# A change to a kernel

A Trainium2 kernel in raw Bass. Each change is traced through the code before it is run; then its result is given, and at the end why.

## The inputs

From the reference program:

~~~python
kernel_name = 'mk_xattn_ffn_d2_seqx_r8_44d623'
~~~

The reference program's inputs, by name, type and shape:

~~~text
x: float32 [32, 128, 128]
ctx_1024: float32 [32, 120, 128]
L0_xattn_fm_w: float32 [8, 8]
L0_xattn_fm_b: float32 [8]
L0_xattn_fc_w: float32 [128, 256]
L0_xattn_fc_b: float32 [128]
L0_ffn_w_red: float32 [128, 16]
L0_ffn_wg: float32 [8, 16]
L0_ffn_w1: float32 [8, 128, 512]
L0_ffn_b1: float32 [8, 512]
L0_ffn_w2: float32 [8, 512, 128]
L0_ffn_b2: float32 [8, 128]
L1_xattn_ln_g: float32 [128]
L1_xattn_ln_b: float32 [128]
L1_xattn_cln_g: float32 [128]
L1_xattn_cln_b: float32 [128]
L1_xattn_Wq: float32 [128, 1024]
L1_xattn_Wkv: float32 [128, 128]
L1_xattn_Wo: float32 [1024, 128]
L1_xattn_Wff1: float32 [128, 1024]
L1_xattn_Wff2: float32 [512, 128]
L1_ffn_router_w: float32 [8, 128]
L1_ffn_w1: float32 [8, 128, 512]
L1_ffn_w2: float32 [8, 512, 128]
~~~

## The kernel

This version passes the check below. Parts that the changes do not touch are left out, as marked.

~~~python
from contextlib import ExitStack
import concourse.bass as bass
# ... lines 3 to 8 stand in the diff
ACT = mybir.ActivationFunctionType
AX = mybir.AxisListType.X
B = 32
S = 128
D = 128
C = 120
H = 16
E = 8
F = 512
FC = F // 128
G = 4
# ... lines 20 to 25 stand in the diff
REGION = B * S + 128
DUMMY = E * REGION
PADS = E + E - 1
NT0 = B + E - 1
NT1 = 2 * B + E - 1
# ... lines 31 to 34 left out
K_EOFF = K_IOTA8 + E
K_PART = K_EOFF + E
K_TILE = K_PART + 1
# ... lines 38 to 44 stand in the diff
    eng.wait_ge(sem, n)
def steps(eng, begin, first, last, end, unroll, body):
# ... lines 47 to 53 left out
def alone(eng, tick, *waits):
    if all(isinstance(n, int) for _, n in waits):
        for sem, n in waits:
            reached(eng, sem, n)
        return
    for sem, n in waits:
        reached(eng, sem, n)
    eng.sem_inc(tick[eng.engine.name], 1)
def at_step(i, n):
    return isinstance(i, int) and i == n
def inside(i, shift, n=B):
    return not isinstance(i, int) or 0 <= i + shift < n
def build(nc, A):
    ctx = ExitStack()
    with ctx:
        def sb(name, shape, dt=F32):
            return ctx.enter_context(nc.sbuf_tensor(name, shape, dt))
        def sem(name):
            return ctx.enter_context(nc.semaphore(name))
        bank = [ctx.enter_context(nc.psum_tensor(f"bank{n}", [128, 512], F32)) for n in range(8)]
        xs = [nc.dram_tensor(f"sorted{n}", (DUMMY + (E - 1) * 128, PITCH), F32, kind="Internal").ap() for n in range(2)]
        ys = [nc.dram_tensor(f"expert_out{n}", ((1 + n) * B * S + PADS * 128, D), F32, kind="Internal").ap()
              for n in range(2)]
        cst = sb("cst", [128, K_N])
        x = sb("x_sb", [S, B, D])
        cx = sb("cx", [C, B, D])
# ... lines 80 to 82 left out
        vbias = sb("vbias", [128, 128])
        fcw = sb("fcw", [128, 2, D])
        fcb = sb("fcb", [128, D])
        wred = sb("wred", [16, D])
        wg = sb("wg", [E, 16])
        wgn = sb("wgn", [E, 16])
        wgT = sb("wgT", [16, E])
# ... lines 90 to 101 stand in the diff
        wo = sb("wo", [128, 8, D])
        wf1 = sb("wf1", [D, 2, F])
        wf2 = sb("wf2", [128, FC, D])
        lnp = sb("lnp", [D, 4])
        identb = sb("identb", [128, 128], BF16)
        trib = sb("trib", [128, 128], BF16)
        oneb = sb("oneb", [128, 128], BF16)
        sel0 = sb("sel0", [128, 4, G * C], BF16)
        sel1 = sb("sel1", [128, 8, C], BF16)
        ident = cst[:, K_ID:K_ID + 128]
        base = sb("base", [128, E])
# ... lines 113 to 122 stand in the diff
        mvc = sb("mvc", [128, 2, 2])
# ... lines 124 to 135 left out
        vz = sb("vz", [128, 128])
# ... lines 137 to 139 left out
        mx = sb("mx", [128, 128], BF16)
        mT = sb("mT", [128, 128], BF16)
        PT = sb("PT", [C, 4, 512])
        rec = sb("rec", [128, H])
        on = sb("on", [128, 1024])
# ... lines 145 to 153 left out
        hot = sb("hot", [128, 3, E], BF16)
        pos = sb("pos", [128, E])
        junk = sb("junk", [128, 8])
        junk2 = sb("junk2", [128, 8])
        slf = sb("slf", [128, 2])
        negm = sb("negm", [128, 1])
# ... lines 160 to 173 stand in the diff
        made_z = sem("made_z")
        with nc.Block() as block:
            @block.sync
            def _(sp):
# ... lines 178 to 205 stand in the diff
                v.tensor_copy(oneb[:], cst[:, K_ONE:K_ONE + 128]).then_inc(made, 1)
                for j in range(4):
                    v.tensor_scalar(sel0[:, j, :], cst[:, K_SEL0:K_SEL0 + G * C], cst[:, K_QUART + j:K_QUART + j + 1],
# ... lines 209 to 243 stand in the diff
            chain = sems["chain"]
            K = sems["K"]
# ... lines 246 to 290 left out
        (xr_stat, xr_rstd, xr_norm, tr_done, tr_out, lg_done, rk_done, chain, gexp) = (sem("a_" + n) for n in (
            "xr_stat", "xr_rstd", "xr_norm", "tr_done", "tr_out", "lg_done", "rk_done", "chain", "gexp"))
        scat = [sem(f"a_scat{p}") for p in range(2)]
# ... lines 294 to 300 stand in the diff
                def body(i, p):
# ... lines 302 to 340 left out
                    if inside(i, 2):
# ... lines 342 to 344 left out
                        pe.transpose(bank[4][:, 0:128], xn[:, p, :], ident)
                        pe.transpose(bank[4][:, 128:128 + C], cn[:, p, :], ident[0:C, 0:C]).then_inc(tf_done, 1)
# ... lines 347 to 352 stand in the diff
                        for c in range(2):
                            mm = pe.matmul(bank[1][:, 0:D], oT[:, 128 * c:128 * c + 128], fcw[:, c, :],
                                           start=(c == 0), stop=(c == 1))
# ... lines 356 to 365 stand in the diff
                        for j in range(4):
                            reached(pe, p_exp, 4 * i + j + 1)
# ... lines 368 to 449 left out
            def _(v):
                def body(i, p):
# ... lines 452 to 460 left out
                    if inside(i, -2):
# ... lines 462 to 464 left out
                        v.tensor_scalar(xr[:, p, 0, 0:D], x[:, bass.ds(i - 2, 1), :].rearrange("p b d -> p (b d)"),
                                        mv1[:, p, 0:1], rst[:, p, 1:2], ALU.subtract, ALU.mult).then_inc(xr_norm, 1)
                    if inside(i, 3):
                        if at_step(i, -3):
# ... lines 469 to 474 stand in the diff
                        alone(v, tick, (x_stat, 2 * (i + 3) + 1))
                        v.bn_aggr(mv[:, q, :], st6[:, 0, :]).then_inc(x_stat, 1)
                    if inside(i, -2):
# ... lines 478 to 513 stand in the diff
            def _(pool):
                def body(i, p):
# ... lines 516 to 520 left out
                    if inside(i, 3):
# ... lines 522 to 527 stand in the diff
                            "p b d -> p (b d)")).then_inc(c_copy, 1)
                        alone(pool, tick, (x_stat, 2 * (i + 3) + 2), (x_norm, i + 2))
# ... lines 530 to 535 stand in the diff
                                           fcb[:], ALU.add).then_inc(xpb_done, 1)
                    if inside(i, -1):
                        alone(pool, tick, (xr_stat, 2 * i))
                        pool.tensor_scalar(rstt[:, 1:2], mv1[:, q, 1:2], EPS, None, ALU.add).then_inc(xr_rstd, 1)
                        pool.wait_ge(xr_rstd, 2 * i - 1)
                        pool.tensor_tensor(rst[:, q, 1:2], rstt[:, 1:2], halves[:, 0:1], ALU.pow).then_inc(xr_rstd, 1)
                    if inside(i, -2):
                        alone(pool, tick, (xr_norm, i - 1))
                        pool.tensor_copy(xr[:, p, 0, D:ROW].bitcast(U32),
                                         cst[:, bass.ds(K_BACK + 2 * (i - 2), 1)]).then_inc(back0, 1)
# ... lines 546 to 548 left out
                steps(pool, -3, 5, 28, B + 1, 2, body)
# ... lines 550 to 557 stand in the diff
                    count = [0]
                    def step(ins):
                        count[0] += 1
# ... lines 561 to 592 stand in the diff
                    else:
                        v.wait_ge(ge, 1)
# ... lines 595 to 623 stand in the diff
            last = NT - 3
# ... lines 625 to 634 stand in the diff
                    def load(t, k):
                        r = sp.value_load(rtab[0:1, bass.ds(t, 1)], min_val=0, max_val=DUMMY + (E - 2) * 128)
                        reached(sp, t_done, t - 3)
                        reached(sp, back_out, t - 3)
                        sp.dma_start(xt[:, k, :], xs[layer][bass.ds(r, 128), 0:ROW]).then_inc(x_in[k], 16)
                    def body(t, k):
                        if at_step(t, -2):
                            load(0, 0)
                            load(1, 1)
                        if inside(t, 4, NT):
                            load(t + 4, k)
                    steps(sp, -2, 5, last - 4, NT, 4, body)
                @block.gpsimd
                def _(pool):
# ... lines 649 to 662 left out
                    for k in range(4):
                        pool.wait_ge(y_out[k], 16 * len(range(k, NT, 4)))
                @block.tensor
                def _(pe):
                    def body(t, k):
                        p = k % 2
# ... lines 669 to 701 stand in the diff
                    def body(t, k):
                        p = k % 2
# ... lines 704 to 749 stand in the diff
        y_in = [sem(f"b_y_in{p}") for p in range(2)]
        (x2_done, x_stat, c_stat, x_rstd, x_norm, c_norm, tf_done, tf_out, q_done, q_out, kv_done, kv_out,
         q_cast) = (sem("b_" + n) for n in (
# ... lines 753 to 760 left out
        (xr_stat, xr_rstd, xr_norm, xr_copy, tr_done, tr_out, lg_done, rk_done, chain) = (sem("b_" + n) for n in (
            "xr_stat", "xr_rstd", "xr_norm", "xr_copy", "tr_done", "tr_out", "lg_done", "rk_done", "chain"))
        K1 = 13
        ROUTE1 = dict(logits=bank[7][:, 0:E], ranks=bank[7][:, 128:128 + E],
                      totals=bank[7][:, 256:256 + E], chain=chain, K=K1)
        with nc.Block() as block:
            @block.sync
            def _(sp):
# ... lines 769 to 779 stand in the diff
                def body(i, p):
# ... lines 781 to 901 left out
            def _(act):
                def body(i, p):
# ... lines 904 to 931 left out
                    if inside(i, 2):
                        act.wait_ge(q_done, 2 * i + 5)
                        act.activation(qf[:, p, 0:512], bank[4][:, :], ACT.Copy).then_inc(q_out, 1)
                        act.wait_ge(kv_done, i + 3)
# ... lines 936 to 943 stand in the diff
            def _(v):
# ... lines 945 to 1031 left out
            def _(pool):
                def body(i, p):
                    q = 1 - p
                    if inside(i, -2):
                        alone(pool, tick, (xr_stat, 2 * (i - 1)))
# ... lines 1037 to 1042 stand in the diff
                        pool.tensor_copy(qb[:, 0, 0:512], qf[:, q, 0:512]).then_inc(q_cast, 1)
# ... lines 1044 to 1062 left out
                                                    xr[:, p, n, :], None).then_inc(scat2[p], 16)
# ... lines 1064 to 1072 stand in the diff
            def load(eng, n, y, row0):
                src = ys[1][row0 + n * CH * S:row0 + (n + 1) * CH * S, :]
                eng.dma_start(y[:, n * CH:(n + 1) * CH, :],
                              src.rearrange("(b s) d -> s b d", s=S)).then_inc(y_in[n], 16)
            @block.scalar
            def _(act):
                for n in range(B // CH):
                    load(act, n, y2, B * S)
            @block.vector
            def _(v):
                for n in range(B // CH):
                    v.wait_ge(y_in[n], 32)
                    for b in range(n * CH, (n + 1) * CH):
                        v.scalar_tensor_tensor(out=x[:, b, :], in0=y1[:, b, :], scalar=gate[:, 0, b:b + 1],
                                               in1=x[:, b, :], op0=ALU.mult, op1=ALU.add).then_inc(first, 1)
                    v.wait_ge(first, (n + 1) * CH)
                    for b in range(n * CH, (n + 1) * CH):
                        v.scalar_tensor_tensor(out=x[:, b, :], in0=y2[:, b, :], scalar=gate[:, 1, b:b + 1],
                                               in1=x[:, b, :], op0=ALU.mult, op1=ALU.add).then_inc(second, 1)
            @block.sync
            def _(sp):
                for n in range(B // CH):
                    load(sp, n, y1, 0)
                for n in range(B // CH):
                    sp.wait_ge(second, (n + 1) * CH)
                    sp.dma_start(A["out"][:, n * CH:(n + 1) * CH, :],
                                 x[:, n * CH:(n + 1) * CH, :]).then_inc(o_store, 16)
                sp.wait_ge(o_store, 16 * (B // CH))
def shape_constants(np):
# ... lines 1102 to 1115 left out
    k[:, K_TILE:K_TILE + NT1 + 1] = np.arange(NT1 + 1)
# ... lines 1117 to 1122 stand in the diff
           L1_xattn_cln_b, L1_xattn_Wq, L1_xattn_Wkv, L1_xattn_Wo, L1_xattn_Wff1, L1_xattn_Wff2,
# ... lines 1124 to 1131 left out
    for h in range(H):
        g, j = divmod(h, 4)
        for s in range(2):
# ... lines 1135 to 1150 stand in the diff
         for k, a in arrays.items()}
    A["out"] = nc.dram_tensor("out_x", (S, B, D), F32, kind="ExternalOutput").ap()
# ... lines 1153 to 1155 left out
~~~

## The check

Each version is built for the chip and then run in the instruction-level simulator with its race detector on. The run must end, and the outputs must be finite and agree with the reference within bounds. A version can fail by a data race, a semaphore race, a deadlock, NaN or inf, wrong values, a read of memory that it has not written, or a refusal by the build. The simulator fills memory that was never written with NaN and refuses most reads of bytes that still belong to an earlier tile.

## Change 1, to the kernel above

~~~diff
--- before.py
+++ after.py
@@ -3,6 +3,7 @@
 from concourse import mybir
 F32 = mybir.dt.float32
 BF16 = mybir.dt.bfloat16
+F16 = mybir.dt.float16
 U32 = mybir.dt.uint32
 I32 = mybir.dt.int32
 ALU = mybir.AluOpType
@@ -20,6 +21,7 @@
 HD0 = 8
 HD1 = 64
 EPS = 1e-5
+FIRST_X = 7
 OFF = -200.0
 ROW = D + 1
 PITCH = 144
@@ -38,7 +40,9 @@
 K_QUART = K_TILE + NT1 + 1
 K_BACK = K_QUART + 4
 K_PAD = K_BACK + 2 * B
-K_N = K_PAD + 2 * PADS
+K_HOT = K_PAD + 2 * PADS
+K_N = K_HOT + E
+WCH = 2 * E * F // B
 def reached(eng, sem, n):
     if isinstance(n, int) and n <= 0:
         return
@@ -90,12 +94,13 @@
         wsq = sb("wsq", [E, 4])
         halves = sb("halves", [128, 2])
         router = [sb(f"router{n}", [D, E]) for n in range(2)]
-        w1 = sb("w1", [D, E, F])
-        w2 = sb("w2", [128, E, FC, D])
-        shared = sb("shared", [128, E * F])
-        kz = shared[:, 0:2 * 4 * G * C].rearrange("p (s j c) -> p s j c", s=2, j=4)
-        b1 = shared[:].rearrange("p (e f) -> p e f", e=E)
-        b2 = sb("b2", [128, E, D])
+        w_hi = sb("w_hi", [128, 2 * E * F], F16)
+        w_lo = sb("w_lo", [128, 2 * E * F], F16)
+        w_new = sb("w_new", [128, 2, WCH])
+        bias = sb("bias", [64, F + D])
+        bias_hl = sb("bias_hl", [64, F + D], F16)
+        hotrow = sb("hotrow", [64, E, 128], F16)
+        kz = sb("kz", [128, 2, 4, G * C])
         wq = sb("wq", [D, 1024])
         wk2 = sb("wk2", [D, 2, HD1])
         wv1 = sb("wv1", [D, HD1])
@@ -113,10 +118,11 @@
         slotp = sb("slotp", [128, 2, 2], U32)
         gsum = sb("gsum", [128, B])
         gate = sb("gate", [128, 2, B])
-        padidx = sb("padidx", [128, E], U32)
+        padrow = sb("padrow", [1, E], I32)
         tcnt = sb("tcnt", [128, 4, E])
         tint = sb("tint", [128, E], I32)
         trow = sb("trow", [1, 3, NT1])
+        trow8 = sb("trow8", [1, NT1, E])
         etab = sb("etab", [1, NT1 + 8], I32)
         rtab = sb("rtab", [1, NT1 + 8], I32)
         mv = sb("mv", [128, 2, 2])
@@ -160,14 +166,17 @@
         yg = sb("yg", [128, 2, D])
         xt = sb("xt", [128, 4, ROW])
         back = sb("back", [128, 4], U32)
-        xtT = sb("xtT", [128, 2, 128])
-        hb = sb("hb", [128, 2, F])
+        xt_hi = sb("xt_hi", [128, 2, 128], F16)
+        xt_lo = sb("xt_lo", [128, 2, 128], F16)
         hg = sb("hg", [128, 2, F])
-        hT = sb("hT", [128, 2, F])
+        hg_hi = sb("hg_hi", [128, 2, F], F16)
+        hg_lo = sb("hg_lo", [128, 2, F], F16)
         yo = sb("yo", [128, 4, D])
-        ld_cst, ld_x0, ld_x, ld_w0, ld_moe0 = (sem(n) for n in ("ld_cst", "ld_x0", "ld_x", "ld_w0", "ld_moe0"))
-        ld_w1, ld_moe1 = sem("ld_w1"), sem("ld_moe1")
+        ld_cst, ld_x0, ld_x, ld_w0 = (sem(n) for n in ("ld_cst", "ld_x0", "ld_x", "ld_w0"))
+        ld_w1 = sem("ld_w1")
         made = sem("made")
+        made_b = sem("made_b")
+        ld_wg, ld_x1, ld_bias, bias_done = sem("ld_wg"), sem("ld_x1"), sem("ld_bias"), sem("bias_done")
         tick = {"DVE": sem("tick_vector"), "Pool": sem("tick_gpsimd")}
         made_p = sem("made_p")
         made_t = sem("made_t")
@@ -178,28 +187,29 @@
                 sp.dma_start(cst[:], A["cst"]).then_inc(ld_cst, 16)
                 sp.dma_start(x[:, 0:2, :], A["x"][:, 0:2, :]).then_inc(ld_x0, 16)
                 sp.dma_start(cx[:, 0:2, :], A["cx"][:, 0:2, :]).then_inc(ld_x0, 16)
-                sp.dma_start(x[:, 2:B, :], A["x"][:, 2:B, :]).then_inc(ld_x, 16)
-                sp.dma_start(cx[:, 2:B, :], A["cx"][:, 2:B, :]).then_inc(ld_x, 16)
-                sp.dma_start(w1[:], A["w1_0"]).then_inc(ld_moe0, 16)
-                sp.dma_start(w2[:], A["w2_0"]).then_inc(ld_moe0, 16)
-                sp.dma_start(b2[:], A["b2"].partition_broadcast(128)).then_inc(ld_moe0, 16)
             @block.scalar
             def _(act):
+                act.dma_start(wg[:], A["wg"]).then_inc(ld_wg, 16)
                 for dst, src in ((wz[:], A["wz"]), (zbias[:], A["zb"]), (vbias[:], A["vb"].partition_broadcast(128)),
-                                 (fcw[:], A["fcw"]), (fcb[:], A["fcb"].partition_broadcast(128)),
-                                 (wred[:], A["wred"]), (wg[:], A["wg"])):
+                                 (wred[:], A["wred"]), (fcw[:], A["fcw"]), (fcb[:], A["fcb"].partition_broadcast(128))):
                     act.dma_start(dst, src).then_inc(ld_w0, 16)
-                for dst, src in ((wq[:], A["wq"]), (wk2[:, 0, :], A["wk"]), (wk2[:, 1, :], A["wk"]), (wv1[:], A["wv"]),
-                                 (wo[:], A["wo"]), (wf1[:], A["wf1"]), (wf2[:], A["wf2"]), (lnp[:], A["lnp"]),
-                                 (router[1][:], A["router"])):
-                    act.dma_start(dst, src).then_inc(ld_w1, 16)
             @block.vector
             def _(v):
                 v.memset(mx[:], 0.0).then_inc(made, 1)
+                v.memset(bias[:], 0.0).then_inc(made_b, 1)
                 v.memset(halves[:, 0:1], -0.5).then_inc(made, 1)
                 v.memset(halves[:, 1:2], 0.5).then_inc(made, 1)
                 v.memset(v0[:, :, :, 16:17], 1.0).then_inc(made, 1)
                 v.memset(v1[:, :, HD1:HD1 + 1], 1.0).then_inc(made, 1)
+                v.wait_ge(ld_wg, 16)
+                v.tensor_tensor_reduce(wgn[:], wg[:], wg[:], 1.0, 0.0, ALU.mult, ALU.add,
+                                       wsq[:, 0:1]).then_inc(made, 1)
+                v.wait_ge(made_p, 1)
+                v.tensor_scalar(wsq[:, 2:3], wsq[:, 1:2], 1e-4, None, ALU.max).then_inc(made, 1)
+                v.wait_ge(made, 7)
+                v.reciprocal(wsq[:, 3:4], wsq[:, 2:3]).then_inc(made, 1)
+                v.wait_ge(made, 8)
+                v.tensor_scalar(wgn[:], wg[:], wsq[:, 3:4], None, ALU.mult).then_inc(made, 1)
                 v.wait_ge(ld_cst, 16)
                 v.tensor_copy(identb[:], ident).then_inc(made, 1)
                 v.tensor_copy(trib[:], cst[:, K_TRI:K_TRI + 128]).then_inc(made, 1)
@@ -209,35 +219,31 @@
                                     None, ALU.mult).then_inc(made, 1)
                 v.tensor_copy(sel1[:].rearrange("p a b -> p (a b)"), cst[:, K_SEL1:K_SEL1 + 8 * C]).then_inc(made, 1)
                 v.tensor_copy(base[:], cst[:, K_EOFF:K_EOFF + E]).then_inc(made, 1)
-                v.wait_ge(ld_w0, 112)
+                v.wait_ge(made_t, 1)
+                v.tensor_copy(wgT[:], bank[0][0:16, 0:E]).then_inc(made, 1)
+                v.wait_ge(ld_w0, 96)
+                v.tensor_copy(hotrow[:], cst[0:64, K_HOT:K_HOT + E].rearrange("p (e o) -> p e o", o=1).broadcast_to(
+                    [64, E, 128])).then_inc(made_b, 1)
                 v.tensor_tensor(wz[:].rearrange("p g c -> p (g c)"), wz[:].rearrange("p g c -> p (g c)"),
                                 cst[:, K_SIGN:K_SIGN + 512], ALU.mult).then_inc(made, 1)
                 v.tensor_tensor(zbias[:], zbias[:], cst[:, K_SCOL:K_SCOL + 1], ALU.mult).then_inc(made, 1)
-                v.wait_ge(made, 16)
+                v.wait_ge(made, 21)
                 v.tensor_copy(wv0[:].rearrange("p (g j e) -> p g j e", g=G, j=4),
                               wz[:].rearrange("p g (j e) -> p g j e", j=4)[:, :, :, 0:HD0]).then_inc(made, 1)
-                v.tensor_tensor_reduce(wgn[:], wg[:], wg[:], 1.0, 0.0, ALU.mult, ALU.add,
-                                       wsq[:, 0:1]).then_inc(made, 1)
-                v.wait_ge(made_p, 1)
-                v.tensor_scalar(wsq[:, 2:3], wsq[:, 1:2], 1e-4, None, ALU.max).then_inc(made, 1)
-                v.wait_ge(made, 19)
-                v.reciprocal(wsq[:, 3:4], wsq[:, 2:3]).then_inc(made, 1)
-                v.wait_ge(made, 20)
-                v.tensor_scalar(wgn[:], wg[:], wsq[:, 3:4], None, ALU.mult).then_inc(made, 1)
-                v.wait_ge(made_t, 1)
-                v.tensor_copy(wgT[:], bank[0][0:16, 0:E]).then_inc(made, 1)
                 v.wait_ge(made_t, 2)
                 v.tensor_copy(router[0][:], bank[1][:, 0:E]).then_inc(made, 1)
             @block.gpsimd
             def _(pool):
-                pool.memset(kz, 0.0).then_inc(made_z, 1)
-                pool.wait_ge(made, 18)
+                pool.wait_ge(made, 6)
                 pool.tensor_tensor(wsq[:, 1:2], wsq[:, 0:1], halves[0:E, 1:2], ALU.pow).then_inc(made_p, 1)
+                pool.memset(kz[:], 0.0).then_inc(made_z, 1)
             @block.tensor
             def _(pe):
-                pe.wait_ge(made, 21)
+                pe.wait_ge(made, 9)
+                pe.wait_ge(ld_cst, 16)
                 pe.transpose(bank[0][0:16, 0:E], wgn[:], ident[0:E, 0:E]).then_inc(made_t, 1)
-                pe.wait_ge(made, 22)
+                pe.wait_ge(ld_w0, 96)
+                pe.wait_ge(made, 19)
                 pe.matmul(bank[1][:, 0:E], wred[:], wgT[:], start=True, stop=True).then_inc(made_t, 1)
         def route(layer, v, p, b, sems, part):
             logits, ranks, totals = sems["logits"], sems["ranks"], sems["totals"]
@@ -294,7 +300,37 @@
         c_copy = sem("a_c_copy")
         back0, back1 = sem("a_back"), sem("b_back")
         ROUTE0 = dict(logits=bank[0][:, 0:E], ranks=bank[2][:, 0:E], totals=bank[2][:, 64:64 + E], chain=chain, K=10)
+        w_in = [[sem(f"w{layer}_in{p}") for p in range(2)] for layer in range(2)]
+        w_split = [sem(f"w{layer}_split") for layer in range(2)]
+        def load_weights(eng, layer):
+            def load(n, p):
+                reached(eng, w_split[layer], 3 * (n - 1))
+                eng.dma_start(w_new[:, p, :], A[f"w12_{layer}"][:, bass.ds(n * WCH, WCH)]).then_inc(w_in[layer][p], 16)
+            load(0, 0)
+            load(1, 1)
+            with eng.Fori(2, B - 1, 2) as n:
+                load(n, 0)
+                load(n + 1, 1)
+        def split_weights(pool, layer, n, p):
+            alone(pool, tick, (w_in[layer][p], 8 * (n - p) + 16))
+            part = bass.ds(n * WCH, WCH)
+            pool.tensor_copy(w_hi[:, part], w_new[:, p, :]).then_inc(w_split[layer], 1)
+            alone(pool, tick, (w_split[layer], 3 * n + 1))
+            pool.tensor_tensor(w_lo[:, part], w_new[:, p, :], w_hi[:, part], ALU.subtract).then_inc(w_split[layer], 2)
         with nc.Block() as block:
+            @block.sync
+            def _(sp):
+                for b0, b1_, ready in ((2, FIRST_X, ld_x1), (FIRST_X, B, ld_x)):
+                    sp.dma_start(x[:, b0:b1_, :], A["x"][:, b0:b1_, :]).then_inc(ready, 16)
+                    sp.dma_start(cx[:, b0:b1_, :], A["cx"][:, b0:b1_, :]).then_inc(ready, 16)
+                for row in (0, 32):
+                    sp.dma_start(bias[row:row + E, 0:F], A["b1"]).then_inc(ld_bias, 16)
+                    sp.dma_start(bias[row:row + E, F:F + D], A["b2"]).then_inc(ld_bias, 16)
+                for dst, src in ((wq[:], A["wq"]), (wk2[:, 0, :], A["wk"]), (wk2[:, 1, :], A["wk"]), (wv1[:], A["wv"]),
+                                 (wo[:], A["wo"]), (wf1[:], A["wf1"]), (wf2[:], A["wf2"]), (lnp[:], A["lnp"]),
+                                 (router[1][:], A["router"])):
+                    sp.dma_start(dst, src).then_inc(ld_w1, 16)
+                load_weights(sp, 0)
             @block.tensor
             def _(pe):
                 mtp = bank[3][:, 0:64].bitcast(BF16)
@@ -347,6 +383,12 @@
                     if inside(i, 0):
                         pv(1)
                         st(3)
+                    if inside(i, -2):
+                        pe.wait_ge(chain, 10 * (i - 2) + 6)
+                        if inside(i, 0):
+                            pe.wait_ge(p_exp, 4 * i + 3)
+                        pe.matmul(ROUTE0["ranks"], trib[:], hot[:, 0, :], start=True, stop=True)
+                        pe.matmul(ROUTE0["totals"], oneb[:], hot[:, 0, :], start=True, stop=True).then_inc(rk_done, 1)
                     if inside(i, -1):
                         pe.wait_ge(ot_out, i)
                         reached(pe, x1_done, i - 1)
@@ -356,10 +398,6 @@
                         mm.then_inc(fc_done, 1)
                     if inside(i, 0):
                         pv(2)
-                    if inside(i, -2):
-                        pe.wait_ge(chain, 10 * (i - 2) + 6)
-                        pe.matmul(ROUTE0["ranks"], trib[:], hot[:, 0, :], start=True, stop=True)
-                        pe.matmul(ROUTE0["totals"], oneb[:], hot[:, 0, :], start=True, stop=True).then_inc(rk_done, 1)
                     if inside(i, 1):
                         pe.wait_ge(q_cast, i + 2)
                         pe.wait_ge(k_exp, 5 * i + 6)
@@ -469,6 +507,8 @@
                             v.wait_ge(ld_x0, 32)
                             v.wait_ge(made, 23)
                         elif at_step(i, -1):
+                            v.wait_ge(ld_x1, 32)
+                        elif at_step(i, FIRST_X - 3):
                             v.wait_ge(ld_x, 32)
                         xi = x[:, bass.ds(i + 3, 1), :].rearrange("p b d -> p (b d)")
                         v.bn_stats(st6[:, 0, :], xi).then_inc(x_stat, 1)
@@ -478,36 +518,49 @@
                         v.wait_ge(lg_done, i - 1)
                         reached(v, gexp, i - 2)
                         route(0, v, p, i - 2, ROUTE0, 0)
+                    if inside(i, -2):
+                        v.wait_ge(rk_done, i - 1)
+                        route(0, v, p, i - 2, ROUTE0, 1)
                     if inside(i, -1):
                         v.wait_ge(fc_done, i)
                         v.wait_ge(xpb_done, i)
                         xo = x[:, bass.ds(i - 1, 1), :].rearrange("p b d -> p (b d)")
                         v.tensor_tensor(xo, bank[1][:, 0:D], xpb[:, q, :], ALU.add).then_inc(x1_done, 1)
+                    def maxima(j):
+                        v.wait_ge(sm_done, 4 * i + j + 5)
+                        v.tensor_reduce(mx[:, 32 * j:32 * j + G], bank[j][:, 0:G * C].rearrange("p (g k) -> p g k", g=G),
+                                        AX, ALU.max).then_inc(max_done, 1)
+                    if inside(i, 1):
+                        maxima(0)
+                    if inside(i, -1):
                         alone(v, tick, (x1_done, i))
                         v.bn_stats(st6[:, 1, :], xo).then_inc(xr_stat, 1)
+                    if inside(i, 1):
+                        maxima(1)
+                    if inside(i, -1):
                         alone(v, tick, (xr_stat, 2 * i - 1))
                         v.bn_aggr(mv1[:, q, :], st6[:, 1, :]).then_inc(xr_stat, 1)
+                    if inside(i, 1):
+                        maxima(2)
+                        maxima(3)
+                    if inside(i, 2):
+                        v.wait_ge(zv_done, i + 3)
+                        reached(v, v_exp, 2 * i + 4)
+                        v.tensor_tensor(vz[0:C, :], bank[4][0:C, 256:384], vbias[0:C, :], ALU.add).then_inc(vz_done, 1)
+                    if inside(i, 1):
+                        v.wait_ge(mt_done, i + 2)
+                        v.tensor_copy(mT[:], mtp_v).then_inc(mt_out, 1)
+                    if at_step(i, 4):
+                        v.wait_ge(ld_bias, 64)
+                        v.tensor_copy(bias_hl[:], bias[:]).then_inc(bias_done, 1)
+                        v.wait_ge(bias_done, 1)
+                        v.tensor_tensor(bias_hl[32:64, :], bias[32:64, :], bias_hl[32:64, :],
+                                           ALU.subtract).then_inc(bias_done, 1)
                     if inside(i, 3):
                         v.wait_ge(x_rstd, 2 * (i + 3) + 2)
                         reached(v, tf_done, i + 2)
                         v.tensor_scalar(xn[:, q, :], xi, mv[:, q, 0:1], rst[:, q, 0:1], ALU.subtract,
                                         ALU.mult).then_inc(x_norm, 1)
-                    if inside(i, -2):
-                        v.wait_ge(rk_done, i - 1)
-                        route(0, v, p, i - 2, ROUTE0, 1)
-                    if inside(i, 1):
-                        for j in range(4):
-                            v.wait_ge(sm_done, 4 * i + j + 5)
-                            v.tensor_reduce(mx[:, 32 * j:32 * j + G],
-                                            bank[j][:, 0:G * C].rearrange("p (g k) -> p g k", g=G), AX,
-                                            ALU.max).then_inc(max_done, 1)
-                    if inside(i, 2):
-                        v.wait_ge(zv_done, i + 3)
-                        reached(v, v_exp, 2 * i + 4)
-                        v.tensor_tensor(vz[0:C, :], bank[4][0:C, 256:384], vbias[0:C, :], ALU.add).then_inc(vz_done, 1)
-                    if inside(i, 1):
-                        v.wait_ge(mt_done, i + 2)
-                        v.tensor_copy(mT[:], mtp_v).then_inc(mt_out, 1)
                 mtp_v = bank[3][:, 0:64].bitcast(BF16)
                 steps(v, -3, 5, 28, B + 1, 2, body)
             @block.gpsimd
@@ -522,6 +575,8 @@
                         if at_step(i, -3):
                             pool.wait_ge(ld_x0, 32)
                         elif at_step(i, -1):
+                            pool.wait_ge(ld_x1, 32)
+                        elif at_step(i, FIRST_X - 3):
                             pool.wait_ge(ld_x, 32)
                         reached(pool, tf_done, i + 2)
                         pool.tensor_copy(cn[:, q, :], cx[:, bass.ds(i + 3, 1), :].rearrange(
@@ -530,6 +585,8 @@
                         pool.tensor_scalar(rstt[:, 0:1], mv[:, q, 1:2], EPS, None, ALU.add).then_inc(x_rstd, 1)
                         pool.wait_ge(x_rstd, 2 * (i + 3) + 1)
                         pool.tensor_tensor(rst[:, q, 0:1], rstt[:, 0:1], halves[:, 0:1], ALU.pow).then_inc(x_rstd, 1)
+                    if inside(i, 0):
+                        split_weights(pool, 0, i, p)
                     if inside(i, 0):
                         reached(pool, x1_done, i - 1)
                         pool.tensor_tensor(xpb[:, p, :], x[:, bass.ds(i, 1), :].rearrange("p b d -> p (b d)"),
@@ -550,8 +607,8 @@
         def table_and_pads(layer, NT, tag):
             tab, pads, pad_zero = sem(tag + "tab"), sem(tag + "pads"), sem(tag + "pad_zero")
             pad = qf[:].rearrange("p a b -> p (a b)")[:, 0:PADS * ROW].rearrange("p (k a) -> p k a", a=ROW)
-            gt = sem(tag + "gates")
-            ge = sem(tag + "gate_exp")
+            if layer == 1:
+                ge = sem(tag + "gate_exp")
             with nc.Block() as block:
                 @block.vector
                 def _(v):
@@ -561,32 +618,31 @@
                         ins.then_inc(tab, 1)
                         v.wait_ge(tab, count[0])
                     n, tl, cum, dd = (tcnt[:, k, :] for k in range(4))
-                    step(v.tensor_scalar(pos[:], base[:], cst[:, K_PART:K_PART + 1], None, ALU.add))
-                    step(v.tensor_copy(padidx[:], pos[:]))
+                    step(v.tensor_copy(padrow[:], base[0:1, :]))
                     v.wait_ge(pad_zero, 1)
                     step(v.tensor_copy(pad[:, :, D:ROW].bitcast(U32).rearrange("p k a -> p (k a)"),
                                        cst[:, K_PAD + layer * PADS:K_PAD + (layer + 1) * PADS]))
-                    v.memset(junk[:], 1.0).then_inc(gt, 1)
+                    step(v.memset(junk[:], 1.0))
                     step(v.tensor_tensor(n, base[:], cst[:, K_EOFF:K_EOFF + E], ALU.subtract))
                     step(v.tensor_scalar(n, n, 127.0, None, ALU.add))
                     step(v.tensor_copy(tint[:], n))
                     step(v.tensor_scalar(tint[:], tint[:], 7, None, ALU.arith_shift_right))
                     step(v.tensor_copy(tl, tint[:]))
-                    v.wait_ge(gt, 1)
                     step(v.tensor_tensor_scan(cum, junk[:], tl, 0.0, ALU.mult, ALU.add))
                     step(v.tensor_scalar(dd, tl, -128.0, float(REGION), ALU.mult, ALU.add))
                     t = cst[0:1, K_TILE:K_TILE + NT]
                     ex, row, s1 = (trow[:, k, 0:NT] for k in range(3))
-                    step(v.memset(ex, 0.0))
-                    step(v.tensor_scalar(row, t, 128.0, None, ALU.mult))
-                    for e in range(E):
-                        step(v.scalar_tensor_tensor(out=ex, in0=t, scalar=cum[0:1, e:e + 1], in1=ex,
-                                                    op0=ALU.is_ge, op1=ALU.add))
-                        step(v.tensor_scalar(s1, t, cum[0:1, e:e + 1], dd[0:1, e:e + 1], ALU.is_ge, ALU.mult))
-                        step(v.tensor_tensor(row, row, s1, ALU.add))
-                    step(v.tensor_scalar(s1, ex, float(E - 1), None, ALU.min))
-                    step(v.tensor_copy(etab[:, 0:NT], s1))
+                    behind = trow8[:, 0:NT, :]
+                    by_expert = lambda a: a[0:1, :].rearrange("p (o e) -> p o e", o=1).broadcast_to([1, NT, E])
+                    step(v.tensor_tensor(behind, t.rearrange("p (n o) -> p n o", o=1).broadcast_to([1, NT, E]),
+                                         by_expert(cum), ALU.is_ge))
+                    step(v.tensor_reduce(ex, behind, AX, ALU.add))
+                    step(v.tensor_tensor(behind, behind, by_expert(dd), ALU.mult))
+                    step(v.tensor_reduce(s1, behind, AX, ALU.add))
+                    step(v.scalar_tensor_tensor(out=row, in0=t, scalar=128.0, in1=s1, op0=ALU.mult, op1=ALU.add))
                     step(v.tensor_copy(rtab[:, 0:NT], row))
+                    step(v.tensor_scalar(ex, ex, float(E - 1), None, ALU.min))
+                    step(v.tensor_copy(etab[:, 0:NT], ex))
                     step(v.tensor_copy(base[:], cst[:, K_EOFF:K_EOFF + E]))
                     if layer == 0:
                         step(v.reciprocal(gate[:, 0, :], gsum[:]))
@@ -595,29 +651,29 @@
                         step(v.tensor_scalar(gsum[:], gate[:, 1, :], 1.0, None, ALU.add))
                         step(v.reciprocal(gate[:, 0, :], gsum[:]))
                         step(v.tensor_tensor(gate[:, 1, :], gate[:, 1, :], gate[:, 0, :], ALU.mult))
-                if layer == 0:
-                    @block.sync
-                    def _(sp):
-                        sp.dma_start(b1, A["b1"].partition_broadcast(128)).then_inc(ld_moe0, 16)
-                else:
+                @block.sync
+                def _(sp):
+                    for e in range(E):
+                        if e == 0:
+                            sp.wait_ge(tab, 1)
+                        r = sp.value_load(padrow[0:1, e:e + 1], min_val=0, max_val=DUMMY - 128)
+                        if e == 0:
+                            sp.wait_ge(tab, 2)
+                        sp.dma_start(xs[layer][bass.ds(r, 128), 0:ROW], pad[:, e, :]).then_inc(pads, 16)
+                    sp.dma_start(xs[layer][DUMMY:DUMMY + (E - 1) * 128, 0:ROW].rearrange("(k s) a -> s k a", s=128),
+                                 pad[:, E:PADS, :]).then_inc(pads, 16)
+                    sp.wait_ge(pads, 16 * (E + 1))
+                if layer == 1:
                     @block.scalar
                     def _(act):
                         act.activation(gate[:, 1, :], gsum[:], ACT.Exp).then_inc(ge, 1)
                 @block.gpsimd
                 def _(pool):
                     pool.memset(pad, 0.0).then_inc(pad_zero, 1)
-                    pool.wait_ge(tab, 3)
-                    pool.dma_start(xs[layer][DUMMY:DUMMY + (E - 1) * 128, 0:ROW].rearrange("(k s) a -> s k a", s=128),
-                                   pad[:, E:PADS, :]).then_inc(pads, 16)
-                    for e in range(E):
-                        pool.indirect_dma_start(xs[layer], bass.IndirectOffsetOnAxis(ap=padidx[:, e:e + 1], axis=0),
-                                                pad[:, e, :], None).then_inc(pads, 16)
-                    pool.wait_ge(pads, 16 * (E + 1))
-                    if layer == 0:
-                        for q in range(2):
+                    for q in range(2):
+                        if layer == 0:
                             pool.wait_ge(scat[q], 8 * B)
-                    else:
-                        for q in range(2):
+                        else:
                             pool.wait_ge(scat2[q], 16 * B)
         table_and_pads(0, NT0, "t0_")
         def experts(layer, NT, tag):
@@ -625,10 +681,8 @@
             x_in = [sem(f"{tag}x_in{k}") for k in range(4)]
             y_out = [sem(f"{tag}y_out{k}") for k in range(4)]
             back_out = sem(tag + "back_out")
-            (t_done, t_out, h_done, hb_done, g_done, ht_done, ht_out, y_done, y_sb) = (
-                sem(tag + n) for n in ("t_done", "t_out", "h_done", "hb_done", "g_done", "ht_done", "ht_out",
-                                       "y_done", "y_sb"))
-            ld = (ld_moe0, 64) if layer == 0 else (ld_moe1, 32)
+            (t_done, hi_out, lo_out, h_done, g_done, lo_done, y_done, y_sb) = (
+                sem(tag + n) for n in ("t_done", "hi_out", "lo_out", "h_done", "g_done", "lo_done", "y_done", "y_sb"))
             with nc.Block() as block:
                 @block.sync
                 def _(sp):
@@ -669,33 +723,38 @@
                         if inside(t, 2, NT):
                             k2 = (k + 2) % 4
                             pe.wait_ge(x_in[k2], 4 * (t + 2 - k2) + 16)
-                            reached(pe, t_out, t + 1)
+                            reached(pe, lo_out, t + 1)
                             pe.transpose(bank[6 + p][:, 0:128], xt[:, k2, 0:D], ident).then_inc(t_done, 1)
                         if inside(t, 1, NT):
-                            if at_step(t, -1):
-                                pe.wait_ge(*ld)
                             e = pe.value_load(etab[0:1, bass.ds(t + 1, 1)], min_val=0, max_val=E - 1)
-                            reached(pe, (hb_done if layer == 0 else g_done), t)
-                            pe.wait_ge(t_out, t + 2)
-                            pe.matmul(bank[1 - p][:, :], xtT[:, 1 - p, :],
-                                      w1[:].rearrange("p e f -> p (e f)")[:, bass.ds(e * F, F)],
-                                      start=True, stop=True).then_inc(h_done, 1)
+                            reached(pe, g_done, 2 * t)
+                            pe.wait_ge(lo_out, t + 2)
+                            for c in range(FC):
+                                o = bank[1 - p][:, 128 * c:128 * c + 128]
+                                if layer == 0:
+                                    pe.matmul(o, bias_hl[:, 128 * c:128 * c + 128],
+                                              hotrow[:].rearrange("p e n -> p (e n)")[:, bass.ds(e * 128, 128)],
+                                              start=True, stop=False)
+                                at = bass.ds(e * F + c * 128, 128)
+                                pe.matmul(o, w_hi[:, at], xt_hi[:, 1 - p, :], start=(layer == 1), stop=False)
+                                pe.matmul(o, w_hi[:, at], xt_lo[:, 1 - p, :], start=False, stop=False)
+                                mm = pe.matmul(o, w_lo[:, at], xt_hi[:, 1 - p, :], start=False, stop=True)
+                            mm.then_inc(h_done, 1)
                         if inside(t, -1, NT):
                             e = pe.value_load(etab[0:1, bass.ds(t - 1, 1)], min_val=0, max_val=E - 1)
-                            pe.wait_ge(ht_out, t)
+                            pe.wait_ge(lo_done, t)
                             reached(pe, y_sb, t - 2)
+                            o = bank[5 - p][:, 0:D]
+                            if layer == 0:
+                                pe.matmul(o, hotrow[:].rearrange("p e n -> p (e n)")[:, bass.ds(e * 128, 128)],
+                                          bias_hl[:, F:F + D], start=True, stop=False)
                             for c in range(FC):
-                                mm = pe.matmul(bank[5 - p][:, 0:D], hT[:, 1 - p, 128 * c:128 * c + 128],
-                                               w2[:].rearrange("p e c d -> p (e c d)")[:, bass.ds(e * F + c * D, D)],
-                                               start=(c == 0), stop=(c == FC - 1))
+                                at = bass.ds(e * F + (E * F + c * 128), 128)
+                                hi, lo = (h[:, 1 - p, 128 * c:128 * c + 128] for h in (hg_hi, hg_lo))
+                                pe.matmul(o, hi, w_hi[:, at], start=(layer == 1 and c == 0), stop=False)
+                                pe.matmul(o, hi, w_lo[:, at], start=False, stop=False)
+                                mm = pe.matmul(o, lo, w_hi[:, at], start=False, stop=(c == FC - 1))
                             mm.then_inc(y_done, 1)
-                        if inside(t, 0, NT):
-                            pe.wait_ge(g_done, t + 1)
-                            reached(pe, ht_out, t - 1)
-                            for c in range(FC):
-                                mm = pe.transpose(bank[2 + p][:, 128 * c:128 * c + 128],
-                                                  hg[:, p, 128 * c:128 * c + 128], ident)
-                            mm.then_inc(ht_done, 1)
                     steps(pe, -2, 5, last, NT, 4, body)
                 @block.scalar
                 def _(act):
@@ -704,46 +763,33 @@
                         if inside(t, 2, NT):
                             act.wait_ge(t_done, t + 3)
                             reached(act, h_done, t + 1)
-                            act.activation(xtT[:, p, :], bank[6 + p][:, 0:128], ACT.Copy).then_inc(t_out, 1)
+                            act.activation(xt_hi[:, p, :], bank[6 + p][:, 0:128], ACT.Copy).then_inc(hi_out, 1)
                         if inside(t, 1, NT):
-                            reached(act, ht_done, t)
-                            if layer == 0:
-                                act.wait_ge(hb_done, t + 2)
-                                act.activation(hg[:, 1 - p, :], hb[:, 1 - p, :], ACT.Gelu).then_inc(g_done, 1)
-                            else:
-                                act.wait_ge(h_done, t + 2)
-                                act.activation(hg[:, 1 - p, :], bank[1 - p][:, :], ACT.Gelu).then_inc(g_done, 1)
+                            act.wait_ge(h_done, t + 2)
+                            reached(act, lo_done, t)
+                            act.activation(hg[:, 1 - p, :], bank[1 - p][:, :], ACT.Gelu).then_inc(g_done, 1)
+                            reached(act, y_done, t)
+                            act.activation(hg_hi[:, 1 - p, :], bank[1 - p][:, :], ACT.Gelu).then_inc(g_done, 1)
                     steps(act, -2, 5, last, NT, 4, body)
                 @block.vector
                 def _(v):
                     def body(t, k):
                         p = k % 2
-                        if inside(t, 1, NT) and layer == 0:
-                            if at_step(t, -1):
-                                v.wait_ge(ld_moe0, 64)
-                            e = v.value_load(etab[0:1, bass.ds(t + 1, 1)], min_val=0, max_val=E - 1)
-                            reached(v, g_done, t)
-                            v.wait_ge(h_done, t + 2)
-                            v.tensor_tensor(hb[:, 1 - p, :], bank[1 - p][:, :],
-                                            shared[:, bass.ds(e * F, F)],
-                                            ALU.add).then_inc(hb_done, 1)
+                        if inside(t, 2, NT):
+                            v.wait_ge(hi_out, t + 3)
+                            v.tensor_tensor(xt_lo[:, p, :], bank[6 + p][:, 0:128], xt_hi[:, p, :],
+                                            ALU.subtract).then_inc(lo_out, 1)
                         if inside(t, -1, NT):
-                            if layer == 0:
-                                e = v.value_load(etab[0:1, bass.ds(t - 1, 1)], min_val=0, max_val=E - 1)
                             v.wait_ge(y_done, t)
                             k1 = (k - 1) % 4
                             if inside(t, -5, NT):
                                 v.wait_ge(y_out[k1], 4 * (t - 1 - k1))
-                            if layer == 0:
-                                v.tensor_tensor(yo[:, k1, :], bank[5 - p][:, 0:D],
-                                                b2[:].rearrange("p e d -> p (e d)")[:, bass.ds(e * D, D)],
-                                                ALU.add).then_inc(y_sb, 1)
-                            else:
-                                v.tensor_copy(yo[:, k1, :], bank[5 - p][:, 0:D]).then_inc(y_sb, 1)
-                        if inside(t, 0, NT):
-                            v.wait_ge(ht_done, t + 1)
-                            reached(v, y_done, t - 1)
-                            v.tensor_copy(hT[:, p, :], bank[2 + p][:, :]).then_inc(ht_out, 1)
+                            v.tensor_copy(yo[:, k1, :], bank[5 - p][:, 0:D]).then_inc(y_sb, 1)
+                        if inside(t, 1, NT):
+                            v.wait_ge(g_done, 2 * t + 4)
+                            reached(v, y_done, t)
+                            v.tensor_tensor(hg_lo[:, 1 - p, :], hg[:, 1 - p, :], hg_hi[:, 1 - p, :],
+                                            ALU.subtract).then_inc(lo_done, 1)
                     steps(v, -2, 5, last, NT, 4, body)
         experts(0, NT0, "e0_")
         scat2 = [sem(f"b_scat{p}") for p in range(2)]
@@ -769,11 +815,16 @@
                 def load(b, p):
                     reached(sp, x2_done, b - 1)
                     sp.dma_start(yg[:, p, :], ys[0][bass.ds(b * S, S), :]).then_inc(y_in[p], 16)
-                load(0, 0)
-                load(1, 1)
+                def load_w(b, p):
+                    reached(sp, w_split[1], 3 * (b - 1))
+                    sp.dma_start(w_new[:, p, :], A["w12_1"][:, bass.ds(b * WCH, WCH)]).then_inc(w_in[1][p], 16)
+                for b in range(2):
+                    load(b, b)
+                    load_w(b, b)
                 with sp.Fori(2, B - 1, 2) as b:
-                    load(b, 0)
-                    load(b + 1, 1)
+                    for p in range(2):
+                        load(b + p if p else b, p)
+                        load_w(b + p if p else b, p)
             @block.tensor
             def _(pe):
                 mtp = bank[3][:, 0:64].bitcast(BF16)
@@ -936,8 +987,6 @@
                         act.activation(kf[:, p, 0:C], bank[7][:, 0:C], ACT.Copy).then_inc(kv_out, 1)
                         act.activation(kb[:, 0, 0:C], bank[7][:, 0:C], ACT.Copy).then_inc(kv_out, 1)
                         act.activation(v1[:, p, 0:HD1], bank[7][0:C, 128:128 + HD1], ACT.Copy).then_inc(kv_out, 1)
-                act.dma_start(w1[:], A["w1_1"]).then_inc(ld_moe1, 16)
-                act.dma_start(w2[:], A["w2_1"]).then_inc(ld_moe1, 16)
                 act.wait_ge(ld_w1, 144)
                 steps(act, -3, 5, 28, B + 1, 2, body)
             @block.vector
@@ -1037,6 +1086,8 @@
                         pool.tensor_scalar(rstt[:, 1:2], mv1[:, p, 1:2], EPS, None, ALU.add).then_inc(xr_rstd, 1)
                         pool.wait_ge(xr_rstd, 2 * (i - 2) + 1)
                         pool.tensor_tensor(rst[:, p, 1:2], rstt[:, 1:2], halves[:, 0:1], ALU.pow).then_inc(xr_rstd, 1)
+                    if inside(i, 0):
+                        split_weights(pool, 1, i, p)
                     if inside(i, 1):
                         reached(pool, sm_done, 4 * (i + 1))
                         alone(pool, tick, (q_out, i + 2))
@@ -1064,9 +1115,8 @@
                 steps(pool, -3, 5, 28, B + 1, 2, body)
         table_and_pads(1, NT1, "t1_")
         experts(1, NT1, "e1_")
-        CH = 4
-        y1 = w1[:].rearrange("p e f -> p (e f)").rearrange("p (b d) -> p b d", d=D)
-        y2 = w2[:].rearrange("p e c d -> p (e c) d")
+        CH = 8
+        y1, y2 = (w[:].bitcast(F32).rearrange("p (b d) -> p b d", d=D) for w in (w_hi, w_lo))
         y_in = [sem(f"c_y_in{n}") for n in range(B // CH)]
         first, second, o_store = sem("c_first"), sem("c_second"), sem("o_store")
         with nc.Block() as block:
@@ -1117,6 +1167,7 @@
     k[:, K_QUART:K_QUART + 4] = r[:, None] // 32 == np.arange(4)
     k[:, K_BACK:K_BACK + 2 * B] = r[:, None] + (S * np.arange(B)[:, None] + [0, B * S]).reshape(-1)
     k[:, K_PAD:K_PAD + 2 * PADS] = r[:, None] + (np.array([[1], [2]]) * B * S + 128 * np.arange(PADS)).reshape(-1)
+    k[:64, K_HOT:K_HOT + E] = r[:64, None] % 32 == np.arange(E)
     return k
 def kernel(x, ctx_1024, L0_xattn_fm_w, L0_xattn_fm_b, L0_xattn_fc_w, L0_xattn_fc_b, L0_ffn_w_red, L0_ffn_wg,
            L0_ffn_w1, L0_ffn_b1, L0_ffn_w2, L0_ffn_b2, L1_xattn_ln_g, L1_xattn_ln_b, L1_xattn_cln_g,
@@ -1135,16 +1186,18 @@
             wz[HD0 * h:HD0 * h + HD0, g, 32 * j + 8 * s:32 * j + 8 * s + 8] = fm_w.T
             zb[32 * j + 8 * s:32 * j + 8 * s + 8, 0] = fm_b
     wkv = n(L1_xattn_Wkv)
-    w2_layout = lambda w: n(w).reshape(E, FC, 128, D).transpose(2, 0, 1, 3)
+    def experts_layout(w1, w2):
+        first = n(w1).transpose(1, 0, 2).reshape(D, E * F)
+        return np.concatenate([first, n(w2).reshape(E, FC, 128, D).transpose(2, 0, 1, 3).reshape(128, E * F)], 1)
     arrays = dict(
         cst=shape_constants(np), x=n(x).transpose(1, 0, 2), cx=n(ctx_1024).transpose(1, 0, 2), wz=wz, zb=zb,
         vb=np.concatenate([fm_b] * H), fcw=n(L0_xattn_fc_w).T.reshape(2, 128, D).transpose(1, 0, 2),
-        fcb=n(L0_xattn_fc_b), wred=n(L0_ffn_w_red).T, wg=n(L0_ffn_wg), w1_0=n(L0_ffn_w1).transpose(1, 0, 2),
-        w2_0=w2_layout(L0_ffn_w2), b1=n(L0_ffn_b1), b2=n(L0_ffn_b2), wq=n(L1_xattn_Wq), wk=wkv[:, :HD1],
+        fcb=n(L0_xattn_fc_b), wred=n(L0_ffn_w_red).T, wg=n(L0_ffn_wg), w12_0=experts_layout(L0_ffn_w1, L0_ffn_w2),
+        b1=n(L0_ffn_b1), b2=n(L0_ffn_b2), wq=n(L1_xattn_Wq), wk=wkv[:, :HD1],
         wv=wkv[:, HD1:], wo=n(L1_xattn_Wo).reshape(8, 128, D).transpose(1, 0, 2),
         wf1=n(L1_xattn_Wff1).reshape(D, 2, F), wf2=n(L1_xattn_Wff2).reshape(FC, 128, D).transpose(1, 0, 2),
         lnp=np.stack([n(L1_xattn_ln_g), n(L1_xattn_ln_b), n(L1_xattn_cln_g), n(L1_xattn_cln_b)], 1),
-        router=n(L1_ffn_router_w).T, w1_1=n(L1_ffn_w1).transpose(1, 0, 2), w2_1=w2_layout(L1_ffn_w2))
+        router=n(L1_ffn_router_w).T, w12_1=experts_layout(L1_ffn_w1, L1_ffn_w2))
     arrays = {"in_" + k: np.ascontiguousarray(a) for k, a in arrays.items()}
     nc = bacc.Bacc("TRN2", target_bir_lowering=False, num_devices=1)
     A = {k[3:]: nc.dram_tensor(k, a.shape, mybir.dt.from_np(a.dtype), kind="ExternalInput").ap()
~~~

### Trace

1. Hunks in order.
- Constants: F16, FIRST_X=7, K_HOT, WCH = 2·8·512/32 = 256.
- Buffers: `w1`, `w2`, `shared` and `b2` become `w_hi`, `w_lo`, `w_new`, `bias`, `bias_hl`, `hotrow` and a separate `kz`. `padrow`, `trow8` and fp16 expert tiles are added.
- Setup block: loads split, `made` renumbered, `ld_wg` added.
- Layer 0 block: weight streaming (`w_in`, `w_split`), routing matmuls on bank 2 moved earlier, DVE order changed.
- `table_and_pads`: broadcast compare, pad DMAs moved to SP.
- `experts`: transposed first product, bias by matmul, new semaphores.
- Layer 1 block: `load_w` and `split_weights`.
- Final block: CH=8 and bitcast views. Host: new layouts.

2. Is `made` still counted correctly? The increments are: mx 1, halves 2 and 3, v0 4, v1 5, reduce 6, max 7, reciprocal 8, wgn 9, identb 10, trib 11, oneb 12, sel0 13 to 16, sel1 17, base 18, wgT 19, wz 20, zbias 21, wv0 22, router 23. Pool waits 6 and reads wsq and halves; both exist. DVE waits 7 before the reciprocal and 8 before wgn. PE waits 9 for wgn and 19 for wgT, and `wv0` waits 21. `made,23` still matches. No cycle: pool needs 6, DVE's max needs `made_p`, and wgT needs `made_t` 1, which PE gives after 9.

3. Are the loads counted? `ld_w0` has six DMAs, 96. `wg` has its own semaphore, 16. `ld_w1` has nine, 144, as ACT waits. `ld_bias` has four, 64. `ld_x1` and `ld_x` have two each, 32. Tile i+3=2 first appears at step -1, and tile 7 at step 4. `steps(v,-3,5,...)` calls steps -3 to 4 with integers, so `at_step(i,4)` and `FIRST_X - 3` are both emitted.

4. Weight ring, layer 0. Load n goes to slot n%2 and waits `w_split >= 3(n-1)`. Load 2 waits 3, which is split 0 complete; load 31 waits 90, which is splits 0 to 29. The consumer waits 8(n-p)+16: tiles 0 and 1 wait 16, tiles 2 and 3 wait 32, tile 31 waits 256, its sixteenth DMA. Each split adds 1 and then 2; the wait 3n+1 lies between them, so the subtraction cannot read `w_hi` early. An increment of 2 is unusual; the Trainium skill allows 1 for compute and does not say that 2 is refused.

5. Bank 2. Can `ranks` overwrite scores not yet read? The new wait `p_exp >= 4*i + 3` covers quarters 0, 1 and 2 of tile i, so the exp on bank 2 is over. At i=32 there is no tile 32, and the last `pv(2)` consumed that exp at i=31. DVE's `route(...,1)` moved up and still waits `rk_done, i-1`. The wait that holds the next scores in bank 2 for that read stands in omitted lines. PE now issues ranks before fc, and DVE takes them in that same order, so the two orders agree on the printed lines.

6. DVE reorder. `xn` for tile i+3 is now written last. PE transposes tile i+2 in step i, so it needs the previous step's `xn`. Pool's `x_norm, i+2` also names the previous step. The maxima are still four, in order, before the mT copy.

7. `bias_hl`. Rows 0 to 7 and 32 to 39 are loaded and the rest memset to zero. The copy fills all 64 rows with the high part; after `bias_done` 1 the lower half becomes the remainder. Both SBUF inputs start at partition 32. `K_HOT` gives r%32 == e, so expert e selects rows e and 32+e: high plus low. No stray row is selected.

8. Pads. `padrow` is tab step 1 and the pad index column step 2; SP waits 1 before its first value_load and 2 before its first DMA. The largest base is 7·4224+4096 = 33664 = DUMMY-128, equal to max_val. Nine DMAs are waited at 144. Pool still waits for both scatter parities.

9. Table. `behind[n,e]` is t_n ≥ cum_e; its sum is the expert number, clamped to 7 afterwards. Multiplied by dd and summed it gives s1, and row is 128t+s1, the same sums as the removed loop. `step` waits after every instruction, so the in-place writes are ordered.

10. Experts, first product. `w_hi[:, at]` as stationary [D,128] with `xt_hi` [D,tokens] gives F by tokens, the layout the second product needs. In layer 0 each chunk starts with its bias matmul. The Trainium skill's PSUM page says a starting matmul clears the bank's bits but not its data; chunk c is complete before c+1 starts, so nothing is lost.

11. Expert slots, middle t=10, p=0. PE writes bank 1 for tile 11 after `g_done` 20, meaning both Gelu reads of tiles 0 to 9. ACT overwrites `xt_hi` for tile 12 after `h_done` 11, tile 10's last reader. DVE writes `xt_lo` after `hi_out` 13, which inherits that. The transpose of tile 12 into bank 6 waits `lo_out` 11, after both readers of tile 10. `hg` waits `lo_done` 10 and `hg_hi` waits `y_done` 10, both tile 9.
Cycle check: y for tile 9 needs `lo_done` 10, made in DVE's step 8, so ACT's `y_done` wait can be met. At t=-1 the waits include `lo_out` 1 and `g_done` 2.

12. Second product: offset 4096+512e+128c matches the host concatenation. Width: the products of the fp16 pair leave a low-by-low term out, tiny against the result.

13. Layer 1 streaming. Could SP's shared queue close a cycle? `load(i+3)` stands behind `load_w(i+2)`, which waits for split i; pool's split i follows a wait for `xr_stat` 2(i-1). Whether DVE needs tile i+3 before that statistic stands in omitted lines. This remains an open risk, not a shown fault.

14. Space: removed w1, w2, shared, b2, xtT, hb, hT total 62464 bytes per partition; added buffers, `padrow` in place of `padidx` aside, total 63456, about 1 KiB more with cst. The full total cannot be formed. The final views: 8192 fp16 become 4096 fp32 = 32·128, and four chunks of 8 match four semaphores at 32.

15. The riskiest printed new access is the earlier `ranks` write to bank 2, closed by `pe.wait_ge(p_exp, 4 * i + 3)`. What remains is the queue order in step 13 and the small space growth. No printed line leads to a failure, so the forecast is a pass.

Verdict before the run: it passes the check (chance of passing: 75 in 100).

### Result

The version passed the check.

## Why change 1 passed

A near version failed with a data race:

~~~text
RaceCondition: Serialization hazard (Pool instruction with Q7 core 2 reading SBUF partitions 32-47 then Pool instruction with Q7 core 0 reading SBUF partitions 32-47): the earlier instruction completes at semaphore $153 >= 16 and engine Pool has only waited for $153 >= 0 when the current instruction issues; two Q7 cores both reading, or both writing, the same 16 SBUF partitions at the same time can corrupt data and hang the Pool engine (seen on trn2 hardware). Make the Pool engine wait for the earlier instruction's completion before it issues the current one.
Earlier instruction:
[cut]
~~~

From that version to this one:

~~~diff
--- before.py
+++ after.py
@@ -551,4 +551,10 @@
                         v.wait_ge(mt_done, i + 2)
                         v.tensor_copy(mT[:], mtp_v).then_inc(mt_out, 1)
+                    if at_step(i, 4):
+                        v.wait_ge(ld_bias, 64)
+                        v.tensor_copy(bias_hl[:], bias[:]).then_inc(bias_done, 1)
+                        v.wait_ge(bias_done, 1)
+                        v.tensor_tensor(bias_hl[32:64, :], bias[32:64, :], bias_hl[32:64, :],
+                                           ALU.subtract).then_inc(bias_done, 1)
                     if inside(i, 3):
                         v.wait_ge(x_rstd, 2 * (i + 3) + 2)
@@ -582,10 +588,4 @@
                     if inside(i, 0):
                         split_weights(pool, 0, i, p)
-                    if at_step(i, 4):
-                        pool.wait_ge(ld_bias, 64)
-                        pool.tensor_copy(bias_hl[:], bias[:]).then_inc(bias_done, 1)
-                        pool.wait_ge(bias_done, 1)
-                        pool.tensor_tensor(bias_hl[32:64, :], bias[32:64, :], bias_hl[32:64, :],
-                                           ALU.subtract).then_inc(bias_done, 1)
                     if inside(i, 0):
                         reached(pool, x1_done, i - 1)
~~~

The fragile place is the bias split. `bias_hl[32:64, :]` starts at partition 32. By the message's rule, cores of a Pool compute instruction count from the operand's start partition, so on Pool core 0 would read partitions 32-47, which core 2 reads in an instruction that starts at 0 and spans them.

In the near version both bias operations ran on Pool. `pool.wait_ge(bias_done, 1)` ordered the subtraction after its own copy, but did not wait for Pool's scatters. The message names an earlier instruction complete at `$153 >= 16`, with Pool having waited only for 0. The later one is this subtraction: core 0 reads 32-47 only where an operand starts at 32, and of the two operations that the diff moves off Pool only this one does. The earlier is likely a first scatter on a parity: `scat` totals `8 * B` = 256 over sixteen scatters, 16 each. Its identity is cut.

Here the split is `v.tensor_copy(bias_hl[:], bias[:])` and `v.tensor_tensor(bias_hl[32:64, :], ...)` on VectorE, so Pool no longer issues the offset read. `v.wait_ge(bias_done, 1)` keeps the same-engine read-after-write safe, which the Trainium skill's VectorE page says the DRAIN does not do. Both inputs start in one quadrant, so that page's two-input hang does not apply. The simulator passed it; a chip is not run.

The trace in hindsight. The forecast was right. Step 7 came nearest: it checked the values of `bias_hl` and that "Both SBUF inputs start at partition 32", which clears VectorE, but never said that the choice of engine is what avoids the Q7 overlap.

Step 6 is false at "Pool's `x_norm, i+2` also names the previous step": step s brings the count to s+4, so i+2 is reached at step i-2.

Steps 5 and 13 left their remaining orders to omitted lines, and step 3 took the integer steps from the omitted body of `steps`. The pass settles, for the simulator, step 13's queue doubt, step 14's space and step 4's increment of 2.

To carry over. When an operation on a partition slice such as `[32:64]` is placed on Pool or moved off it, check which Q7 core serves each group of 16 partitions and whether a Pool wait or an explicit drain covers every earlier Pool instruction in which another core also reads, or also writes, the same group.
